# A change to a kernel

A Trainium2 kernel in raw Bass. Each change is traced through the code before it is run; then its result is given, and at the end why.

## The inputs

The reference program's inputs, by name, type and shape:

~~~text
L0_attn_x: float32 [4, 1024, 256]
L0_attn_Wq: float32 [256, 256]
L0_attn_Wk: float32 [256, 256]
L0_attn_Wv: float32 [256, 256]
L0_attn_Wg: float32 [256, 16]
L0_attn_bg: float32 [16]
L0_attn_Wo: float32 [256, 256]
L0_attn_bo: float32 [256]
L0_ffn_gate_w: float32 [8, 256]
L0_ffn_w_gate: float32 [8, 256, 176]
L0_ffn_w_up: float32 [8, 256, 176]
L0_ffn_w_down: float32 [8, 176, 256]
L0_ffn_shgate_w: float32 [256]
L0_ffn_shw_gate: float32 [256, 352]
L0_ffn_shw_up: float32 [256, 352]
L0_ffn_shw_down: float32 [352, 256]
~~~

## The kernel

This version passes the check below. Parts that the changes do not touch are left out, as marked.

~~~python
import concourse.bass as bass
from concourse import mybir
from collections import namedtuple
from contextlib import ExitStack
import numpy as np
F32 = mybir.dt.float32
# ... lines 7 to 12 stand in the diff
B, L, D = 4, 1024, 256
HEADS, DH = 16, 16
E, HE, HS = 8, 176, 352
P = 128
KD = D // P
GT = 4
GN = GT * P
NT = B * L // P
NG = NT // GT
CB = L // P
NR = E + 2
VW = DH + 2
QKV = 3 * D
CG = 32
LN_EPS, DEN_EPS = 1e-5, 1e-6
# ... lines 28 to 34 stand in the diff
REST = HE - P
DUP = 64
ROUND = 12582912.0
# ... lines 38 to 44 stand in the diff
C_ROPE = C_BLOCK + 8 * VW
C_PAR = C_ROPE + CB * 16
C_TOK = C_PAR + 2
# ... lines 48 to 55 stand in the diff
    c[:, C_ID:C_ID + P] = np.eye(P)
    c[:, C_IOTA:C_HALF] = np.arange(SLOTS + 1)
    c[:, C_HALF:C_HALF + GT] = -0.5
    c[:, C_CAUSAL:C_CAUSAL + P] = p[:, None] <= p[None, :]
    c[:, C_ONES:C_ONES + P] = 1.0
    c[:, C_BLOCK:C_BLOCK + 8 * VW] = (p[:, None] // DH) == (np.arange(8 * VW)[None, :] // VW)
    half = DH // 2
    inv = (np.float32(1.0) / np.float32(10000.0) ** (np.arange(half, dtype=np.float32) / np.float32(half))).astype(np.float32)
    ang = (np.arange(L, dtype=np.float32)[:, None] * inv[None, :]).astype(np.float32)
    tab = np.concatenate([np.cos(ang), np.sin(ang)], 1).astype(np.float32)
# ... lines 66 to 75 stand in the diff
            c[q, C_EXP + h * DH:C_EXP + (h + 1) * DH] = 1.0
    return c
def pads():
# ... lines 79 to 84 stand in the diff
    s = list(v.shape)
    s[axis] = n
    return v.broadcast_to(s)
Use = namedtuple("Use", "bank n full")
Norm = namedtuple("Norm", "kind g f slot before xn used")
RINGS = {"feed": dict(T=(0, 1, 2), GU=(3, 4, 5), PY=(6, 7)),
         "experts": dict(T=(0, 1, 2, 3, 4), G=(5, 6, 7)),
         "attend": dict(QK=(5,), V=(6,), T=(7,), F=(5,), O=(4,), W=(0,), D=(1,), B=(2,), R=(3,))}
# ... lines 93 to 96 left out
XN_OF = {"F": (0, 1, 2), "A": (0,), "R": (1, 3), "U": (0, 0, 2, 0, 2, 1, 0, 2)}
# ... lines 98 to 101 left out
class Plan:
    def __init__(self):
        self.steps, self.at, self.norms = [], {}, []
# ... lines 105 to 109 left out
        self.pending, self.unit_key, self.rs, self.xn_last = [], [], {}, {}
# ... lines 111 to 113 left out
    def take(self, key, kind="T"):
# ... lines 115 to 121 left out
    def add(self, name, *a):
        self.steps.append((name, a))
    def norm(self, kind, g, f, slot, last):
        xn = XN_OF[kind][g % len(XN_OF[kind])]
# ... lines 126 to 132 left out
    def xt(self, r, k):
        before = self.norms[r][4]
# ... lines 135 to 139 left out
    def rout(self, r):
        self.take(("rout", r), self.small(r))
        self.add("rout", r)
    def top(self, r):
# ... lines 144 to 146 left out
    def rank(self, r):
        self.take(("rank", r), self.small(r))
        self.add("rank", r)
    def scale(self, r, half):
# ... lines 151 to 181 left out
    def down(self):
        f, g, hf, j, m = self.pending.pop(0)
# ... lines 184 to 200 left out
        for _, s in sorted(sum(lists, []), key=lambda x: x[0]):
# ... lines 202 to 268 left out
    def attention(self, fill):
        begin, early, late, end = {}, {}, {}, {}
        def put(where, tick, step):
            where.setdefault(tick, []).append(step)
# ... lines 273 to 276 left out
            put(early, i - 10, lambda i=i: (i < GT and self.add("combine", i), self.add("tile_stats", i // GT, i % GT)))
        for g in range(NG):
# ... lines 279 to 283 left out
            for k in range(KD):
                put(late, first - 5 + k, lambda r=r, k=k: (self.take(("xt", r[0], k)), self.add("xt", r[0], k)))
                put(early, first - 4 + k, lambda r=r, k=k: self.add("xt_low", r[0], k))
            put(late, first - 3, lambda r=r, g=g: self.beta(r[0], g))
            put(late, first - 2, lambda g=g: self.decay(g))
            put(end, first - 3, lambda g=g: self.add("beta_tanh", g))
            put(early, first - 2, lambda g=g: self.add("beta_decay", g))
            put(begin if g < NG - 1 else late, first - 1 - g // (NG - 1), lambda g=g: self.add("decay_copy", g))
        for g in range(1, NG):
            put(late, 4 * g - 15, lambda g=g: self.add("sum", 0, g, 0))
            put(late, 4 * g - 13, lambda g=g: self.add("sum", 0, g, 1))
        for i in range(NT):
            if i < GT:
# ... lines 297 to 303 stand in the diff
                     (late, 12), (early, 13), (late, 13), (early, 14))
            if g == NG - 3:
                where = ((early, 6), (end, 6), (early, 7), (late, 7), (early, 8), (late, 8), (end, 8), (early, 9), (early, 9), (late, 9),
                         (late, 9), (early, 10), (late, 10), (early, 11))
            if g == NG - 2:
                where = ((late, 5), (end, 5), (end, 5), (early, 6), (late, 6), (end, 6), (early, 7), (late, 7), (late, 7), (early, 8),
                         (early, 8), (late, 8), (early, 9), (late, 9))
            for (w, k), s in zip(where, steps):
                put(w, t + k, s)
        again = [self.again(g) for g in range(NG)]
        for (w, k), s in zip(((end, 28), (early, 29), (early, 30)), again[0]):
            put(w, k, s)
        for (w, k), s in zip(((late, 31), (early, 32), (late, 32)), again[1]):
            put(w, k, s)
        self.end = [((0, .5, 1, 4, 5, 7, 8, 11, 12, 13.5, 14, 15, 16, 17), self.later(NG - 1))]
        self.end += [((at, at + 2, at + 3), again[g]) for g, at in ((2, 3), (3, 6), (4, 18), (7, 20), (5, 33))]
        self.last = again[6]
# ... lines 321 to 400 left out
def run(plan, parts):
    for name, a in plan.steps:
        if name in parts:
            parts[name](*a)
def build(nc, x_d, wq_d, wk_d, wv_d, wg_d, bg_d, wo_d, bo_d, gw_d, eg_d, eu_d, ed_d, sgw_d, sg_d, su_d, sd_d, c_d, pad_d, xs_d, y_d, out_d):
    plan = Plan()
    at, units, norms = plan.at, plan.unit_key, [Norm(*n) for n in plan.norms]
    ctx = ExitStack()
    with ctx:
        def sb(name, shape, dt=F32):
            return ctx.enter_context(nc.sbuf_tensor(name, shape, dt))
        def sem(name):
            return ctx.enter_context(nc.semaphore(name))
        X = sb("X", [P, NT, D])
        CN = sb("CN", [P, C_ALL])
        SGU = [sb(f"SGU{k}", [P, 2, KD, HS], F32R) for k in "hl"]
        SD = sb("SD", [P, 3, D])
        EGU = [sb(f"EGU{k}", [P, E, KD, 2 * HE], F32R) for k in "hl"]
        ED = [sb(f"ED{k}", [P, E, D], F32R) for k in "hl"]
        ER = sb("ER", [P, E, D], F32R)
        WP = [sb(f"WP{k}", [P, KD, QKV], F32R) for k in "hl"]
        WO = sb("WO", [P, KD, D])
        WR = sb("WR", [P, KD, CG])
        WG = sb("WG", [P, KD, CG])
# ... lines 425 to 436 stand in the diff
        TOP = sb("TOP", [P, GT, 8])
# ... lines 438 to 445 stand in the diff
        EID = sb("EID", [1, SLOTS], I32)
        ROWI = sb("ROWI", [1, SLOTS], I32)
        PADI = sb("PADI", [1, E], I32)
        EIDB = sb("EIDB", [P, SLOTS])
# ... lines 450 to 452 left out
        SLOTW = 2 * KD * GN
        ZN = 5 * SLOTW
        ZH = ZN + 3 * GT * XW
# ... lines 456 to 462 left out
        def zone(a, b):
            top = [a]
            def part(n, dt=F32):
                x = top[0]
                top[0] += n
                assert top[0] <= b, (top, b)
                return MEM[:, x:x + n] if dt == F32 else MEMR[:, x:x + n]
            return part
        part = zone(0, ZN)
        XT = [[part(KD * GN, F32R).rearrange("p (k n) -> p k n", k=KD) for _ in range(2)] for _ in range(5)]
        part = zone(ZN, ZH)
        XN = [part(GT * XW).rearrange("p (c d) -> p c d", c=GT) for _ in range(3)]
        part = zone(ZH, ZT)
        HU = [part(HALF) for _ in range(3)]
        TH = [part(HALF) for _ in range(2)]
        part = zone(ZS, SIZE)
        STG = [part(QKV) for _ in range(2)]
        part = zone(ZT, ZR)
        CMPE = part(SLOTS * (E - 1)).rearrange("p (j e) -> p j e", e=E - 1)
        CNT, TILES, CUM, SHIFT = (part(E) for _ in range(4))
        DIFF = part(E - 1)
        LINE = part(SLOTS)[0:1]
        UNUSED = part(SLOTS)
# ... lines 486 to 493 stand in the diff
        YS = [part(D) for _ in range(YSD)]
        TE = [part(HE) for _ in range(2)]
        H = [part(2 * P) for _ in range(2)]
        WT = part(SLOTS)
        XGR, HTR = ([[part(D, F32R).rearrange("p (k t) -> p k t", k=2) for _ in range(2)] for _ in range(2)] for _ in range(2))
        part = zone(3 * SLOTW, ZN)
        RC, RT = part(2 * D), part(2 * D)
        QK = [part(2 * D) for _ in range(2)]
        VA = [part(HEADS * VW).rearrange("p (h d) -> p h d", d=VW) for _ in range(3)]
# ... lines 503 to 508 stand in the diff
        EN = part(GT)
        IDEC = [part(GT * HEADS).rearrange("p (c h) -> p c h", c=GT) for _ in range(2)]
        PT = [part(2 * GT).rearrange("p (a c) -> p a c", a=2) for _ in range(2)]
        DN, RD = part(HEADS), part(HEADS)
        part = zone(ZH - GT * XW, ZH)
        QM = [part(4 * P).rearrange("p (a o t) -> p a o t", a=2, o=2) for _ in range(2)]
        part = zone(ZS, SIZE)
        OS = part(4 * P)
        XTR = part(KD * GN).rearrange("p (k n) -> p k n", k=KD)
        part = zone(SLOTW, 2 * SLOTW)
        AM = [part(8 * P).rearrange("p (b i t) -> p b i t", b=2, i=4) for _ in range(2)]
        part = zone(ZH, ZT)
# ... lines 521 to 528 left out
        causal = CN[:, C_CAUSAL:C_CAUSAL + P]
        ones = CN[:, C_ONES:C_ONES + P]
# ... lines 531 to 533 left out
        s_full = [sem(f"bank{k}_full") for k in range(8)]
        s_free = [sem(f"bank{k}_free") for k in range(8)]
        s_hbg = sem("gate_bias_halved")
        s_gates = sem("decay_gates_loaded")
        s_const, s_tables, s_small, s_bo, s_wo = (sem(n) for n in ("const_loaded", "tables_loaded", "router_loaded", "bo_loaded", "wo_loaded"))
        s_x = [sem(f"x{g}_loaded") for g in range(NG)]
        s_first = [sem(f"tile{c}_loaded") for c in range(GT)]
        s_stage = [sem(f"stage{k}_loaded") for k in range(2)]
        s_whi = sem("weight_high")
        s_wlo = [sem(f"stage{k}_split") for k in range(2)]
        s_prep, s_clear = sem("router_cleared"), sem("rest_cleared")
        s_var, s_pow, s_rstd, s_xn, s_xh = sem("var"), sem("pow"), sem("rstd"), sem("xn"), sem("xt_high")
        s_sct = [[sem(f"xn{k}_placed_{h}") for h in range(2)] for k in range(4)]
# ... lines 547 to 553 stand in the diff
        s_ys = [sem(f"y{k}_stored") for k in range(YSD)]
        s_yg = [sem(f"got_{k}") for k in range(2)]
        s_sum = [[sem(f"sum{k}_{g}") for g in range(NG)] for k in range(2)]
        s_cmb, s_boa, s_start = sem("combined"), sem("bo_added"), sem("attend_cleared")
        s_ro, s_rl, s_ex, s_qk, s_vc, s_va = (sem(n) for n in ("rope_sum", "relu", "phi_exp", "qk_ready", "v_copied", "v_scaled"))
        s_dp, s_u, s_dsm, s_av, s_sc, s_mask = (sem(n) for n in ("decay", "state", "state_blocks", "values", "scores", "masked"))
        s_out, s_store = sem("out_ready"), sem("stored")
# ... lines 561 to 568 left out
        def ready(eng, key):
            u = at[key]
            eng.wait_ge(s_full[u.bank], u.full + 1)
            return PS[u.bank]
        def taken(eng, key):
            u = at[key]
            eng.wait_ge(s_free[u.bank], u.n + 1)
        def full(key):
            return s_full[at[key].bank]
        def free(key):
            return s_free[at[key].bank]
# ... lines 580 to 612 left out
        for k, (ld, _) in enumerate(pieces):
# ... lines 614 to 617 left out
        def low_by(k):
            return sum(splits[k % 2:k + 1:2])
# ... lines 620 to 622 left out
        def stored(r, k):
            return 16 * GT * sum(n.kind in "FR" and n.xn == k for n in norms[:r])
        first_unit = min(i for i, k in enumerate(units) if k[1] == 1)
        def f_end(f):
            return 1 + max(i for i, n in enumerate(norms) if n.kind in "FR" and n.f == f)
        norm_f = {(n.f, n.g): i for i, n in enumerate(norms) if n.kind in "FU"}
        norm_a = {n.g: i for i, n in enumerate(norms) if n.kind == "A"}
        def routed(r):
# ... lines 631 to 636 stand in the diff
            return n - n // CB
        def sums(f, g):
            return 16 * (f + (g > 0))
        def y_stores(f, k):
# ... lines 641 to 643 left out
        def _(sp):
            for c in range(GT):
                sp.dma_start(X[:, c:c + 1, :], xt_view[:, c:c + 1, :]).then_inc(s_first[c], 16)
            sp.dma_start(CN[:, 0:C_FIRST], c_d[:, 0:C_FIRST]).then_inc(s_const, 16)
            def load(k):
# ... lines 649 to 659 left out
                if g < NG:
                    sp.dma_start(X[:, g * GT:(g + 1) * GT, :], xt_view[:, g * GT:(g + 1) * GT, :]).then_inc(s_x[g], 16)
# ... lines 662 to 664 left out
                if k == 1:
                    sp.dma_start(CN[:, C_FIRST:C_ALL], c_d[:, C_FIRST:C_ALL]).then_inc(s_tables, 16)
# ... lines 667 to 669 left out
            def slots(f):
# ... lines 671 to 674 left out
                if f == 0:
                    sp.dma_start(xs_d[E * ROWS:E * ROWS + P, :], pad_d[E]).then_inc(s_padw, 16)
            def fetch(f, j):
                if j == 0:
# ... lines 679 to 684 left out
                    sp.wait_ge(s_dn, plan.units_by[f])
# ... lines 686 to 699 left out
            def store(g):
# ... lines 701 to 704 left out
                sp.dma_start(ot_view[:, g * GT:(g + 1) * GT, :], X[:, g * GT:(g + 1) * GT, :]).then_inc(s_store, 16)
            run(plan, {"load": load, "slots": slots, "fetch": fetch, "collect": collect, "store": store})
            sp.wait_ge(s_store, 16 * NG)
        @block.gpsimd
        def _(pool):
# ... lines 710 to 719 left out
            def split(k):
                stage = STG[k % 2]
                for i, (rows, a, b, W, which) in enumerate(pieces[k][1]):
                    if low_engine(k, i) != "pool":
                        continue
                    hi, lo = targets(W, which)
                    pool.wait_ge(s_whi, high_by(k) + i + 1)
# ... lines 727 to 743 stand in the diff
                    pool.wait_ge(s_bo, 16)
                if i % GT == 0:
# ... lines 746 to 753 stand in the diff
                    i = n.g * GT + c
                    pool.indirect_dma_start(out=xs_d, out_offset=bass.IndirectOffsetOnAxis(ap=POSU[:, k, i:i + 1], axis=0),
                                            in_=XN[n.xn][:, c, :], in_offset=None).then_inc(s_sct[n.xn][c // 2], 16)
            def expert_start(f):
# ... lines 758 to 761 left out
                pool.wait_ge(s_dn, plan.units_by[f])
# ... lines 763 to 770 left out
            def sum_(f, g, k):
# ... lines 772 to 780 left out
                pool.dma_start(X[:, g * GT:(g + 1) * GT, :], src, accum_op=ALU.add).then_inc(s_sum[k][g], 16)
            def attend_start():
# ... lines 783 to 785 left out
            def proj(n):
# ... lines 787 to 796 left out
            def state(n):
                taken(pool, ("ds", n))
                u = U[n % 2]
                if n % CB == 0:
                    nc.gpsimd.tensor_tensor(u, DS, block2, ALU.mult).then_inc(s_u, 1)
                else:
                    g, c = (n - 1) // GT, (n - 1) % GT
                    nc.gpsimd.tensor_tensor(u, U[(n - 1) % 2], bc(PT[g % 2][:, :, c], 2, 8 * VW), ALU.mult)
                    nc.gpsimd.tensor_tensor(DS, DS, block2, ALU.mult).then_inc(s_dsm, 1)
# ... lines 806 to 810 left out
        def _(act):
            a = nc.scalar.activation
            def split(k):
# ... lines 814 to 816 left out
                for rows, x, y, W, which in pieces[k][1]:
                    a(targets(W, which)[0], STG[k % 2][0:rows, x:y], ACT.Copy).then_inc(s_whi, 1)
            def scale(r, half):
                n = norms[r]
                if half == 0:
                    if n.kind != "U":
                        act.wait_ge(s_rstd, figures(r) + 1)
                    if n.kind == "U" and n.xn == 2:
                        act.wait_ge(s_sc, 4 * NT)
# ... lines 826 to 829 left out
                if stored(r, n.xn) > 0:
                    act.wait_ge(s_sct[n.xn][half], stored(r, n.xn))
                rs, nb = (RSR[:, n.g * GT:(n.g + 1) * GT], NBR[:, n.g * GT:(n.g + 1) * GT]) if n.kind in "RU" else (RS, NB)
                for c in range(2 * half, 2 * half + 2):
                    last = a(XN[n.xn][:, c, 0:D], X[:, n.g * GT + c, :], ACT.Identity, bias=nb[:, c:c + 1], scale=rs[:, c:c + 1])
                if half == 1:
                    last.then_inc(s_xn, 1)
            def xt(r, k):
                n = norms[r]
                t = ready(act, ("xt", r, k))
                if n.kind == "R":
                    if k == 0 and n.g > 0:
                        ready(act, ("rout", [q for q in range(r) if norms[q].kind == "R"][-1]))
                    a(XTR[:, k, :], t[:, :], ACT.Copy).then_inc(free(("xt", r, k)), 1)
                    return
                if k == 0 and n.before is not None:
                    ready(act, n.before)
                if k == 0 and n.kind == "U" and n.slot == 4:
                    for h in range(2):
                        act.wait_ge(s_sct[3][h], stored(r, 3))
                a(XT[n.slot][0][:, k, :], t[:, :], ACT.Copy).then_inc(s_xh, 1)
            def rout(r):
                t = ready(act, ("rout", r))
                n = norms[r]
                if n.f * NG + n.g > 0:
                    prev = [q for q in range(r) if norms[q].kind in "FR"][-1]
                    ready(act, ("logit", prev))
                a(LT, t[:, 0:P], ACT.Copy).then_inc(free(("rout", r)), 1)
# ... lines 858 to 866 stand in the diff
                if f == 1 and m == first_unit:
                    ready(act, ("wo", NT - 1))
                if m >= 2:
                    taken(act, units[m - 2])
                a(TH[m % 2][0:h, :], t[0:h, 0:HALF], ACT.Silu).then_inc(s_th, 1)
            def expert_x(f, j):
                t = ready(act, ("xg", f, j))
                if j >= 2:
                    ready(act, ("g", f, j - 2))
                a(XGR[j % 2][0][:, :, :], t[:, 0:D].rearrange("p (k t) -> p k t", k=KD), ACT.Copy).then_inc(s_xgh, 1)
            def expert_up(f, j):
# ... lines 878 to 880 left out
                a(TE[j % 2], t[:, 0:HE], ACT.Silu).then_inc(s_te, 1)
            def expert_turn(f, j):
# ... lines 883 to 885 left out
                a(HTR[j % 2][0][:, :, :], t[:, 0:D].rearrange("p (k t) -> p k t", k=2), ACT.Copy).then_inc(s_hth, 1)
            def expert_down(f, j):
# ... lines 888 to 892 left out
                a(YS[j % YSD], t[:, 0:D], ACT.Copy, scale=WT[:, j:j + 1]).then_inc(free(("y", f, j)), 1)
            def beta_tanh(g):
# ... lines 895 to 899 left out
                a(BT, t[:, 0:P], ACT.Tanh, bias=HBG[:, 0:1], scale=0.5).then_inc(free(("beta", g)), 1)
            def proj(n):
# ... lines 902 to 906 left out
                a(VA[n % 3][:, :, 0:DH], t[:, 0:D].rearrange("p (h d) -> p h d", h=HEADS), ACT.Copy).then_inc(free(("v", n)), 1)
                taken(act, ("v", n))
                act.sem_inc(s_vc, 1)
            def phi_exp(n):
                act.wait_ge(s_ro, n + 1)
                a(RT, RC, ACT.Relu, scale=-1.0).then_inc(s_rl, 1)
                act.wait_ge(s_rl, n + 1)
                a(RT, RT, ACT.Exp, scale=-1.0).then_inc(s_ex, 1)
            def turn(n):
# ... lines 916 to 926 left out
                last.then_inc(free(("turn", n)), 1)
            def state(n):
                t = ready(act, ("ds", n))
                act.wait_ge(s_u, states(n))
                a(DS, t[:, 0:16 * VW].rearrange("p (a n) -> p a n", a=2), ACT.Copy).then_inc(free(("ds", n)), 1)
            def o_copy(n):
                act.wait_ge(s_av, 2 * n + 2)
                if n >= 1:
                    ready(act, ("back", n - 1))
                a(OS, PS[at["o", n].bank], ACT.Copy).then_inc(free(("o", n)), 1)
            def wo_turn(n):
                t = ready(act, ("wo_turn", n))
# ... lines 939 to 945 stand in the diff
        def _(dve):
            v = nc.vector
            v.memset(WR[:, :, :], 0.0).then_inc(s_prep, 1)
            v.memset(WG[:, :, :], 0.0).then_inc(s_prep, 1)
            v.memset(HBG[:, :], 0.0).then_inc(s_prep, 1)
            def settle():
                dve.drain()
            def split(k):
                stage = STG[k % 2]
                for i, (rows, a, b, W, which) in enumerate(pieces[k][1]):
                    if low_engine(k, i) != "dve":
                        continue
# ... lines 958 to 994 stand in the diff
                t = PS[at["xt", r, k].bank]
# ... lines 996 to 1038 stand in the diff
                dve.wait_ge(s_th, m + 1)
                if m >= 3:
                    dve.wait_ge(s_dn, m - 2)
                v.tensor_tensor(HU[m % 3][0:h, :], t[0:h, HALF:2 * HALF], TH[m % 2][0:h, :], ALU.mult).then_inc(free(("gu", f, g, hf, j)), 1)
            def shared_add(f, g, hf, m):
                i = g * GT + 2 * hf
                dve.wait_ge(s_dn, m + 1)
                t = PS[at["py", f, g, hf].bank]
                if f == 1 and g >= SHARED_LAST and hf == 0:
                    dve.wait_ge(s_sum[1][g], sums(1, g))
                settle()
                for c in range(2):
                    last = v.scalar_tensor_tensor(X[:, i + c, :], t[:, c * D:(c + 1) * D], SGC[:, i + c:i + c + 1], X[:, i + c, :], ALU.mult, ALU.add)
                last.then_inc(free(("py", f, g, hf)), 1)
# ... lines 1053 to 1072 stand in the diff
                v.tensor_tensor_scan(CUM, TILES, TILES, 0.0, ALU.add, ALU.max)
                settle()
                v.tensor_tensor(SHIFT, CUM, TILES, ALU.subtract)
                v.tensor_scalar(UNUSED, iota[:, 0:SLOTS], CUM[:, E - 1:E], None, ALU.is_ge)
                settle()
                v.scalar_tensor_tensor(OFFS[:, :], iota[:, 0:SLOTS], 2.0 * P, UNUSED, ALU.mult, ALU.mult)
                v.scalar_tensor_tensor(SHIFT, iota[:, 0:E], float(ROWS // P), SHIFT, ALU.mult, ALU.subtract)
                settle()
                v.tensor_tensor(CMPE, bc(iota[:, 0:SLOTS], 2, E - 1), bc(CUM[:, 0:E - 1], 1, SLOTS), ALU.is_ge)
                v.tensor_tensor(DIFF, SHIFT[:, 1:E], SHIFT[:, 0:E - 1], ALU.subtract)
                settle()
# ... lines 1084 to 1088 left out
                v.tensor_reduce(LINE, CMPE[0:1], AX.X, ALU.add)
                settle()
                v.scalar_tensor_tensor(LINE, LINE, SHIFT[0:1, 0:1], iota[0:1, 0:SLOTS], ALU.add, ALU.add)
                settle()
                v.scalar_tensor_tensor(LINE, UNUSED[0:1], float(E * ROWS), LINE, ALU.mult, ALU.add)
                settle()
                v.tensor_scalar(ROWI[:, :], LINE, float(E * ROWS // P), float(P), ALU.min, ALU.mult).then_inc(s_eid, 1)
            def expert_x(f, j):
                dve.wait_ge(s_xgh, f * SLOTS + j + 1)
                t = PS[at["xg", f, j].bank]
                v.tensor_tensor(XGR[j % 2][1][:, :, :], t[:, 0:D].rearrange("p (k t) -> p k t", k=KD), XGR[j % 2][0][:, :, :].bitcast(F32),
# ... lines 1100 to 1108 stand in the diff
                dve.wait_ge(s_te, f * SLOTS + j + 1)
                if j == 0:
                    dve.wait_ge(s_pads, f + 1)
# ... lines 1112 to 1120 stand in the diff
                v.tensor_tensor(HTR[j % 2][1][:, :, :], t[:, 0:D].rearrange("p (k t) -> p k t", k=2), HTR[j % 2][0][:, :, :].bitcast(F32),
                                ALU.subtract).then_inc(free(("ht", f, j)), 1)
            def combine(i):
                dve.wait_ge(s_yg[i % 2], 16 * (i // 2 + 1))
                for k in range(2):
                    settle()
                    last = v.tensor_tensor(X[:, i, :], YG[i % 2][:, k], X[:, i, :], ALU.add)
                last.then_inc(s_cmb, 1)
            def store(g):
                if g >= SHARED_LAST:
                    settle()
                    v.sem_inc(s_out, 1)
            def attend_start():
                dve.wait_ge(s_gates, 16 * (KD + GT))
                v.tensor_scalar(HBG[:, :], HBG[:, :], 0.5, None, ALU.mult).then_inc(s_hbg, 1)
            def beta_decay(g):
# ... lines 1137 to 1143 left out
                v.tensor_scalar(EN, CN[:, C_OWN:C_OWN + GT], DP[:, P - 1:P], None, ALU.mult).then_inc(s_dp, 1)
            def decay_copy(g):
# ... lines 1146 to 1151 left out
                v.reciprocal(IDEC[g % 2], t[:, 0:P].rearrange("p (c h) -> p c h", c=GT)[:, :, 0:HEADS]).then_inc(free(("decay", g)), 1)
            def proj(n):
# ... lines 1154 to 1164 left out
                v.tensor_tensor(rt[:, :, 1, :], t[:, :, 0, :], sin, ALU.mult).then_inc(free(("qk", n)), 1)
# ... lines 1166 to 1170 left out
            def mask(n, h):
# ... lines 1172 to 1174 left out
                v.tensor_tensor(AM[h], SCORES[:, 2 * h:2 * h + 2], bc(bc(causal, 1, 4), 1, 2), ALU.mult).then_inc(s_mask, 1)
            def attend(n):
                g, c = n // GT, n % GT
                o = ready(dve, ("back", n)).rearrange("p (h d) -> p h d", d=32)
                v.scalar_tensor_tensor(DN, IDEC[g % 2][:, c, :], DEN_EPS, o[:, :, DH], ALU.mult, ALU.add)
                settle()
                v.reciprocal(RD, DN)
                settle()
                v.tensor_tensor(Y, o[:, :, 0:DH], bc(RD, 2, DH), ALU.mult).then_inc(free(("back", n)), 1)
# ... lines 1184 to 1193 stand in the diff
            mm = nc.tensor.matmul
            PASSES = ((0, 0), (0, 1), (1, 0))
            def split_done(k):
                pe.wait_ge(s_wlo[k % 2], low_by(k))
            def xt(r, k):
                t = fresh(pe, ("xt", r, k))
                if k == 0:
                    pe.wait_ge(s_xn, r + 1)
                for c in range(GT):
                    last = nc.tensor.transpose(t[:, c * P:(c + 1) * P], XN[norms[r].xn][:, c, k * P:(k + 1) * P], ident)
                last.then_inc(full(("xt", r, k)), 1)
            def rout(r):
# ... lines 1206 to 1211 left out
                xt = [XTR] if n.kind == "R" else [x.bitcast(F32) for x in XT[n.slot]]
# ... lines 1213 to 1219 left out
                last.then_inc(full(("rout", r)), 1)
            def logit(r):
                t = fresh(pe, ("logit", r))
                taken(pe, ("rout", r))
                nc.tensor.transpose(t[:, 0:P], LT, ident).then_inc(full(("logit", r)), 1)
            def gate_up(f, g, slot, hf, j, m):
# ... lines 1226 to 1240 left out
                last.then_inc(full(key), 1)
            def down(f, g, hf, j, m):
                h = HJ[j]
                t = PS[at["py", f, g, hf].bank]
                if j == 0:
                    fresh(pe, ("py", f, g, hf))
                if m == 0:
                    pe.wait_ge(s_sd, 32)
                taken(pe, units[m])
                for c in range(2):
                    last = mm(t[:, c * D:(c + 1) * D], HU[m % 3][0:h, c * P:(c + 1) * P], SD[0:h, j, :],
                              start=j == 0 and c == 0, stop=j == 2, skip_group_check=True)
                last.then_inc(s_dn, 1)
            def rank(r):
                t = fresh(pe, ("rank", r))
                n = norms[r]
# ... lines 1257 to 1268 stand in the diff
                for k in range(KD):
                    last = nc.tensor.transpose(t[:, k * P:(k + 1) * P], XG[j % XGD][:, k * P:(k + 1) * P], ident)
                last.then_inc(full(("xg", f, j)), 1)
            ids = {}
            def expert_up(f, j):
# ... lines 1274 to 1286 left out
                last.then_inc(full(("g", f, j)), 1)
            def expert_turn(f, j):
# ... lines 1289 to 1292 left out
                last.then_inc(full(("ht", f, j)), 1)
            def expert_down(f, j):
# ... lines 1295 to 1302 left out
                mm(o, ht[1][0:DUP + REST, 1, :], ER[0:DUP + REST, bass.ds(e, 1), :], start=False, stop=True).then_inc(full(("y", f, j)), 1)
            def beta(r, g):
# ... lines 1305 to 1316 left out
                last.then_inc(full(("beta", g)), 1)
            def decay(g):
# ... lines 1319 to 1324 left out
                last.then_inc(full(("decay", g)), 1)
            def proj(n):
# ... lines 1327 to 1330 left out
                for key, n0, n1 in ((("qk", n), 0, 2 * D), (("v", n), 2 * D, 3 * D)):
# ... lines 1332 to 1337 left out
                    last.then_inc(full(key), 1)
            def turn(n):
# ... lines 1340 to 1343 left out
                last.then_inc(full(("turn", n)), 1)
# ... lines 1345 to 1357 left out
            def state(n):
# ... lines 1359 to 1364 left out
                last.then_inc(full(("ds", n)), 1)
# ... lines 1366 to 1386 left out
            def back(n):
# ... lines 1388 to 1393 left out
                last.then_inc(full(("back", n)), 1)
            def wo_turn(n):
# ... lines 1396 to 1402 left out
                last.then_inc(full(("wo_turn", n)), 1)
            def wo(n):
# ... lines 1405 to 1410 left out
                last.then_inc(full(("wo", n)), 1)
# ... lines 1412 to 1439 left out
~~~

## The check

Each version is built for the chip and then run in the instruction-level simulator with its race detector on. The run must end, and the outputs must be finite and agree with the reference within bounds. A version can fail by a data race, a semaphore race, a deadlock, NaN or inf, wrong values, a read of memory that it has not written, or a refusal by the build. The simulator fills memory that was never written with NaN and refuses most reads of bytes that still belong to an earlier tile.

## Change 1, to the kernel above

~~~diff
--- before.py
+++ after.py
@@ -7,6 +7,7 @@
 F32R = mybir.dt.float32r
 U32 = mybir.dt.uint32
 I32 = mybir.dt.int32
+BF16 = mybir.dt.bfloat16
 ALU = mybir.AluOpType
 ACT = mybir.ActivationFunctionType
 AX = mybir.AxisListType
@@ -28,7 +29,7 @@
 BETA_MIN, BETA_MAX = 0.8, 0.9995
 SLOTS = 2 * NT + E - 1
 ROWS = B * L + P
-XW = D + 4
+XW = D + 3
 YROWS = 2 * B * L + 2 * P * SLOTS
 HALF = GN // 2
 HJ = (P, P, HS - 2 * P)
@@ -38,7 +39,9 @@
 C_ID = 0
 C_IOTA = C_ID + P
 C_HALF = C_IOTA + SLOTS + 1
-C_FIRST = C_HALF + GT
+C_RESET = C_HALF + GT
+C_BASE = C_RESET + E * (GT + 1)
+C_FIRST = C_BASE + E
 C_CAUSAL = C_FIRST
 C_ONES = C_CAUSAL + P
 C_BLOCK = C_ONES + P
@@ -48,8 +51,7 @@
 C_OWN = C_TOK + NT
 C_EXP = C_OWN + GT
 C_ROW = C_EXP + 2 * P
-C_PAD = C_ROW + E
-C_ALL = C_PAD + E
+C_ALL = C_ROW + E
 def constants():
     c = np.zeros((P, C_ALL), np.float32)
     p = np.arange(P)
@@ -66,10 +68,11 @@
     c[:, C_ROPE:C_ROPE + CB * 16] = tab.reshape(CB, P, 16).transpose(1, 0, 2).reshape(P, CB * 16)
     c[:, C_PAR] = (p // DH) % 2 == 0
     c[:, C_PAR + 1] = (p // DH) % 2 == 1
-    c[:, C_TOK:C_TOK + NT] = 2 * (np.arange(NT)[None, :] * P + p[:, None])
+    c[:, C_RESET:C_BASE] = np.arange(E * (GT + 1)) % (GT + 1) > 0
+    c[0, C_BASE:C_BASE + E] = np.arange(E) * ROWS - 1
+    c[:, C_TOK:C_TOK + NT] = 2 * (np.arange(NT)[None, :] * P + p[:, None]) + 0.5
     c[:, C_OWN:C_OWN + GT] = (p[:, None] // 32) == np.arange(GT)[None, :]
     c[:, C_ROW:C_ROW + E] = np.arange(E) * ROWS - 1
-    c[:, C_PAD:C_PAD + E] = np.arange(E) * ROWS
     for q in range(P):
         if q % 32 < HEADS:
             h = q % 32
@@ -79,6 +82,7 @@
     c = np.zeros((E + 1, P, XW), np.float32)
     c[:, :, D] = 2 * B * L + 2 * P * np.arange(E + 1)[:, None] + 2 * np.arange(P)[None, :]
     c[E, :, D] = 2 * B * L + 2 * np.arange(P)
+    c[:, :, D] += 0.5
     return c
 def bc(ap, axis, n):
     v = ap.unsqueeze(axis)
@@ -297,7 +301,8 @@
                 put(late, i - 11, lambda i=i: self.add("collect", i))
             put(late, i - 2, lambda i=i: self.add("bias", i))
         for i in range(NT):
-            put(late, i + 2, lambda i=i: self.add("late_stats", i // GT, i % GT))
+            put(late, i + 2, lambda i=i: self.add("row_mean", i // GT, i % GT))
+            put(end, i + 2, lambda i=i: self.add("row_variance", i // GT, i % GT))
         for g in range(NG - 1):
             t, steps = 4 * g, self.later(g)
             where = ((early, 6), (end, 6), (late, 7), (early, 8), (early, 9), (early, 10), (late, 10), (early, 11), (late, 11), (begin, 12),
@@ -425,12 +430,14 @@
         BO = sb("BO", [P, D])
         HBG = sb("HBG", [P, 1])
         ST = sb("ST", [P, GT, 6])
-        MV = sb("MV", [P, GT, 2])
+        MV = sb("MV", [P, 2, GT, 2])
         VE = sb("VE", [P, GT])
         NM = sb("NM", [P, GT])
         RS = sb("RS", [P, GT])
         NB = sb("NB", [P, GT])
-        MVR = sb("MVR", [P, GT, 2])
+        SUMR = sb("SUMR", [P, GT])
+        NMR = sb("NMR", [P, 2, GT])
+        VARR = sb("VARR", [P, 2, GT])
         RSR = sb("RSR", [P, NT])
         NBR = sb("NBR", [P, NT])
         LG = sb("LG", [P, GT, NR])
@@ -438,8 +445,6 @@
         IDX = sb("IDX", [P, GT, 8], U32)
         TOPI = sb("TOPI", [P, 2, GT])
         GAP = sb("GAP", [P, GT])
-        TGAP = sb("TGAP", [P, GT])
-        SGT = sb("SGT", [P, GT])
         SGC = sb("SGC", [P, NT])
         POSU = sb("POSU", [P, 2, NT], U32)
         POS = sb("POS", [P, 2, GT])
@@ -486,8 +491,7 @@
         part = zone(ZR, ZS)
         HOT = part(2 * GT * E).rearrange("p (k t e) -> p k t e", k=2, e=E)
         TMP = part(2 * GT * E).rearrange("p (k t e) -> p k t e", k=2, e=E)
-        MX, PB = (part(GT * E).rearrange("p (t e) -> p t e", e=E) for _ in range(2))
-        RUN = [part((GT + 1) * E).rearrange("p (t e) -> p t e", e=E) for _ in range(2)]
+        MEMB, RUN = (part(E * (GT + 1)).rearrange("p (e t) -> p e t", e=E) for _ in range(2))
         LT = part(P)
         part = zone(ZN, ZR)
         XG = [part(XW) for _ in range(XGD)]
@@ -503,6 +507,8 @@
         YG = [part(2 * D).rearrange("p (k d) -> p k d", k=2) for _ in range(2)]
         part = zone(ZN - GT * XW, ZN)
         XN.append(part(GT * XW).rearrange("p (c d) -> p c d", c=GT))
+        part = zone(ZN - GT * XW - D // 2, ZN - GT * XW)
+        SQ = part(D // 2).bitcast(BF16)
         part = zone(ZT, ZR)
         QT, KT = ([part(2 * P).rearrange("p (a t) -> p a t", a=2) for _ in range(2)] for _ in range(2))
         BT, DP = part(P), part(P)
@@ -547,7 +553,7 @@
         s_padr, s_padw = sem("pads_ready"), sem("pads_written")
         s_gap, s_e2, s_hot = sem("gap"), sem("weights_tanh"), sem("members")
         s_th, s_dn, s_sd = sem("gate_silu"), sem("down_done"), sem("down_loaded")
-        s_run = sem("members_summed")
+        s_nm, s_sq, s_row = sem("row_mean"), sem("row_variance"), sem("row_numbers")
         s_pos, s_eid, s_dest = sem("rows_ready"), sem("slots_ready"), sem("destinations")
         s_fetch = [sem(f"fetch{k}_done") for k in range(XGD)]
         s_xgh, s_te, s_hth, s_pads = sem("expert_x_high"), sem("expert_silu"), sem("expert_h_high"), sem("pads_cleared")
@@ -631,6 +637,8 @@
             return sum(n.kind in "FR" for n in norms[:r])
         def figures(r):
             return sum(n.kind != "U" for n in norms[:r])
+        def own(r):
+            return sum(n.kind in "FA" for n in norms[:r])
         def highs(r):
             return sum(n.kind != "R" for n in norms[:r])
         def states(n):
@@ -727,17 +735,21 @@
                     nc.gpsimd.tensor_tensor(lo, stage[0:rows, a:b], hi.bitcast(F32), ALU.subtract).then_inc(s_wlo[k % 2], 1)
             def stats(r):
                 n = norms[r]
-                q = figures(r)
-                pool.wait_ge(s_var, q + 1)
-                rs, nb = RS[:, :], NB[:, :]
                 if n.kind == "R":
-                    rs, nb = RSR[:, n.g * GT:(n.g + 1) * GT], NBR[:, n.g * GT:(n.g + 1) * GT]
+                    pool.wait_ge(s_sq, GT * (n.g + 1))
+                    tiles = slice(n.g * GT, (n.g + 1) * GT)
+                    rs, nb, var, mean, sign = RSR[:, tiles], NBR[:, tiles], VARR[:, n.g % 2, :], NMR[:, n.g % 2, :], 16.0
                 else:
+                    pool.wait_ge(s_var, own(r) + 1)
+                    rs, nb, var, mean, sign = RS[:, :], NB[:, :], MV[:, n.g % 2, :, 1], MV[:, n.g % 2, :, 0], -1.0
                     prev = [i for i in range(r) if norms[i].kind in "FA"]
                     if prev:
                         pool.wait_ge(s_xn, prev[-1] + 1)
+                nc.gpsimd.tensor_scalar(NM[:, :], mean, sign, None, ALU.mult)
+                nc.gpsimd.tensor_scalar(VE[:, :], var, LN_EPS, None, ALU.add).then_inc(s_pow, 1)
+                pool.wait_ge(s_pow, 2 * figures(r) + 1)
                 nc.gpsimd.tensor_tensor(rs, VE[:, :], CN[:, C_HALF:C_HALF + GT], ALU.pow).then_inc(s_pow, 1)
-                pool.wait_ge(s_pow, q + 1)
+                pool.wait_ge(s_pow, 2 * figures(r) + 2)
                 nc.gpsimd.tensor_tensor(nb, NM[:, :], rs, ALU.mult).then_inc(s_rstd, 1)
             def bias(i):
                 if i == 0:
@@ -746,8 +758,14 @@
                     pool.wait_ge(s_xn, norm_a[i // GT] + 1)
                 nc.gpsimd.tensor_tensor(X[:, i, :], X[:, i, :], BO[:, :], ALU.add).then_inc(s_boa, 1)
             def place(r):
-                pool.wait_ge(s_pos, routed(r) + 1)
-                pool.wait_ge(s_xn, r + 1)
+                n = norms[r]
+                q = n.f * NG + n.g
+                tiles = slice(n.g * GT, (n.g + 1) * GT)
+                pool.wait_ge(s_e2, q + 1)
+                nc.gpsimd.tensor_scalar(SGC[:, tiles], SGC[:, tiles], 0.25, 0.25, ALU.mult, ALU.add)
+                nc.gpsimd.tensor_copy(XN[n.xn][:, :, D], CN[:, C_TOK + n.g * GT:C_TOK + (n.g + 1) * GT]).then_inc(s_row, 1)
+                pool.wait_ge(s_row, q + 1)
+                pool.wait_ge(s_pos, q + 1)
             def scatter(r, c):
                 n = norms[r]
                 for k in range(2):
@@ -858,9 +876,22 @@
             def top(r):
                 n = norms[r]
                 q = n.f * NG + n.g
+                t = ready(act, ("logit", r))[:, 0:P].rearrange("p (c e) -> p c e", c=GT)
+                if q > 0:
+                    act.wait_ge(s_hot, q)
+                a(LG[:, :, :], t[:, :, 0:NR], ACT.Copy).then_inc(free(("logit", r)), 1)
+            def weights(r):
+                n = norms[r]
+                q = n.f * NG + n.g
                 act.wait_ge(s_gap, q + 1)
-                a(TGAP[:, :], GAP[:, :], ACT.Tanh, scale=0.5)
-                a(SGT[:, :], LG[:, :, E], ACT.Tanh, scale=0.5).then_inc(s_e2, 1)
+                a(XN[n.xn][:, :, D + 2], GAP[:, :], ACT.Tanh, scale=0.5)
+                a(SGC[:, n.g * GT:(n.g + 1) * GT], LG[:, :, E], ACT.Tanh, scale=0.5).then_inc(s_e2, 1)
+            def row_mean(g, c):
+                taken(act, ("wo", g * GT + c))
+                a(NMR[:, g % 2, c:c + 1], SUMR[:, c:c + 1], ACT.Copy, scale=-1.0 / (16 * D)).then_inc(s_nm, 1)
+            def row_variance(g, c):
+                act.wait_ge(s_nm, g * GT + c + 1)
+                a(SQ, X[:, g * GT + c, :], ACT.Square, bias=NMR[:, g % 2, c:c + 1], scale=1.0 / 16, accum_out=VARR[:, g % 2, c:c + 1]).then_inc(s_sq, 1)
             def gate_up(f, g, slot, hf, j, m):
                 h = HJ[j]
                 t = ready(act, ("gu", f, g, hf, j))
@@ -939,7 +970,7 @@
                 if n >= 1:
                     ready(act, ("wo", n - 1))
                 a(YT, t[:, 0:D].rearrange("p (k t) -> p k t", k=KD), ACT.Copy).then_inc(free(("wo_turn", n)), 1)
-            run(plan, {"split": split, "scale": scale, "xt": xt, "rout": rout, "top": top, "gate_up": gate_up, "state": state, "expert_x": expert_x, "expert_up": expert_up,
+            run(plan, {"split": split, "scale": scale, "xt": xt, "rout": rout, "top": top, "weights": weights, "row_mean": row_mean, "row_variance": row_variance, "gate_up": gate_up, "state": state, "expert_x": expert_x, "expert_up": expert_up,
                        "expert_turn": expert_turn, "expert_down": expert_down, "beta_tanh": beta_tanh, "proj": proj, "phi_exp": phi_exp, "turn": turn,
                        "o_copy": o_copy, "wo_turn": wo_turn})
         @block.vector
@@ -958,37 +989,37 @@
                     hi, lo = targets(W, which)
                     dve.wait_ge(s_whi, high_by(k) + i + 1)
                     v.tensor_tensor(lo, stage[0:rows, a:b], hi.bitcast(F32), ALU.subtract).then_inc(s_wlo[k % 2], 1)
+            def unread(r):
+                prev = [i for i in range(r) if norms[i].kind in "FA"]
+                if len(prev) >= 2:
+                    dve.wait_ge(s_rstd, figures(prev[-2]) + 1)
             def stats(r):
                 n = norms[r]
-                settle()
-                if n.kind == "F":
-                    if n.g > 0:
-                        dve.wait_ge(s_x[n.g], 16)
-                    for c in range(GT):
-                        if r == 0:
-                            dve.wait_ge(s_first[c], 16)
-                        v.bn_stats(ST[:, c, :], X[:, n.g * GT + c, :])
-                    settle()
-                    for c in range(GT):
-                        v.bn_aggr(MV[:, c, :], ST[:, c, :])
-                    settle()
-                if r > 0:
-                    dve.wait_ge(s_rstd, figures(r))
-                mv = MVR if n.kind == "R" else MV
-                v.tensor_scalar(VE[:, :], mv[:, :, 1], LN_EPS, None, ALU.add)
-                v.tensor_scalar(NM[:, :], mv[:, :, 0], -1.0, None, ALU.mult).then_inc(s_var, 1)
+                if n.kind != "F":
+                    return
+                settle()
+                if n.g > 0:
+                    dve.wait_ge(s_x[n.g], 16)
+                for c in range(GT):
+                    if r == 0:
+                        dve.wait_ge(s_first[c], 16)
+                    v.bn_stats(ST[:, c, :], X[:, n.g * GT + c, :])
+                settle()
+                unread(r)
+                for c in range(GT):
+                    last = v.bn_aggr(MV[:, n.g % 2, c, :], ST[:, c, :])
+                last.then_inc(s_var, 1)
             def tile_stats(g, c):
                 settle()
                 if g > 0:
                     dve.wait_ge(s_sum[1][g], sums(0, g))
                 v.bn_stats(ST[:, c, :], X[:, g * GT + c, :])
                 settle()
-                v.bn_aggr(MV[:, c, :], ST[:, c, :])
-            def late_stats(g, c):
-                settle()
-                v.bn_stats(ST[:, c, :], X[:, g * GT + c, :])
-                settle()
-                v.bn_aggr(MVR[:, c, :], ST[:, c, :])
+                if c == 0:
+                    unread(norm_a[g])
+                last = v.bn_aggr(MV[:, g % 2, c, :], ST[:, c, :])
+                if c == GT - 1:
+                    last.then_inc(s_var, 1)
             def xt_low(r, k):
                 n = norms[r]
                 dve.wait_ge(s_xh, highs(r) * KD + k + 1)
@@ -996,43 +1027,26 @@
                 v.tensor_tensor(XT[n.slot][1][:, k, :], t[:, :], XT[n.slot][0][:, k, :].bitcast(F32), ALU.subtract).then_inc(free(("xt", r, k)), 1)
             def top(r):
                 n = norms[r]
-                tiles = slice(n.g * GT, (n.g + 1) * GT)
-                t = ready(dve, ("logit", r))[:, 0:P].rearrange("p (c e) -> p c e", c=GT)
+                taken(dve, ("logit", r))
                 if r == 0:
                     dve.wait_ge(s_const, 16)
-                v.tensor_copy(LG[:, :, :], t[:, :, 0:NR]).then_inc(free(("logit", r)), 1)
-                settle()
                 for c in range(GT):
                     v.max(TOP[:, c, :], LG[:, c, 0:E])
                 settle()
                 v.tensor_tensor(GAP[:, :], TOP[:, :, 1], TOP[:, :, 0], ALU.subtract).then_inc(s_gap, 1)
                 for c in range(GT):
                     v.max_index(IDX[:, c, :], TOP[:, c, :], LG[:, c, 0:E])
+                v.tensor_copy(MEMB[:, :, 0], CN[:, C_BASE:C_BASE + E] if n.g == 0 else RUN[:, :, GT])
                 settle()
                 v.tensor_copy(TOPI[:, :, :].rearrange("p k c -> p c k"), IDX[:, :, 0:2])
+                v.tensor_copy(XN[n.xn][:, :, D + 1], IDX[:, :, 0])
                 settle()
                 v.tensor_tensor(HOT, bc(bc(iota[:, 0:E], 1, GT), 1, 2), bc(TOPI[:, :, :], 3, E), ALU.is_equal)
                 settle()
-                v.tensor_tensor(MX, HOT[:, 0], HOT[:, 1], ALU.add).then_inc(s_hot, 1)
-                run_ = RUN[n.g % 2]
-                if n.g == 0:
-                    v.memset(run_[:, 0, :], 0.0)
-                else:
-                    v.tensor_copy(run_[:, 0, :], RUN[1 - n.g % 2][:, GT, :])
-                for c in range(GT):
-                    settle()
-                    last = v.tensor_tensor(run_[:, c + 1, :], run_[:, c, :], MX[:, c, :], ALU.add)
-                last.then_inc(s_run, 1)
-            def weights(r):
-                n = norms[r]
-                tiles = slice(n.g * GT, (n.g + 1) * GT)
-                dve.wait_ge(s_e2, n.f * NG + n.g + 1)
-                settle()
-                v.tensor_scalar(XN[n.xn][:, :, D + 2], TGAP[:, :], -0.25, 0.25, ALU.mult, ALU.add)
-                v.tensor_scalar(XN[n.xn][:, :, D + 3], TGAP[:, :], 0.5, None, ALU.mult)
-                v.tensor_scalar(SGC[:, tiles], SGT[:, :], 0.25, 0.25, ALU.mult, ALU.add)
-                v.tensor_copy(XN[n.xn][:, :, D], CN[:, C_TOK + n.g * GT:C_TOK + (n.g + 1) * GT])
-                v.tensor_copy(XN[n.xn][:, :, D + 1], TOPI[:, 0, :])
+                v.tensor_tensor(MEMB[:, :, 1:GT + 1].rearrange("p e t -> p t e"), HOT[:, 0], HOT[:, 1], ALU.add)
+                settle()
+                v.tensor_tensor_scan(RUN.rearrange("p e t -> p (e t)"), CN[:, C_RESET:C_BASE], MEMB.rearrange("p e t -> p (e t)"), 0.0,
+                                     ALU.mult, ALU.add).then_inc(s_hot, 1)
             def gate_up(f, g, slot, hf, j, m):
                 h = HJ[j]
                 t = PS[at["gu", f, g, hf, j].bank]
@@ -1053,20 +1067,18 @@
             def place(r):
                 n = norms[r]
                 tiles = slice(n.g * GT, (n.g + 1) * GT)
-                t = ready(dve, ("rank", r))
-                v.tensor_tensor(PB, t[:, 0:GT * E].rearrange("p (t e) -> p t e", e=E), bc(CN[:, C_ROW:C_ROW + E], 1, GT), ALU.add).then_inc(free(("rank", r)), 1)
-                settle()
-                v.tensor_tensor(TMP, HOT, bc(PB, 1, 2), ALU.mult)
+                t = ready(dve, ("rank", r))[:, 0:GT * E].rearrange("p (e t) -> p t e", e=E)
+                v.tensor_tensor(TMP, HOT, bc(t, 1, 2), ALU.mult).then_inc(free(("rank", r)), 1)
                 settle()
                 v.tensor_reduce(POS[:, :, :], TMP, AX.X, ALU.add)
                 settle()
                 v.tensor_copy(POSU[:, :, tiles], POS[:, :, :]).then_inc(s_pos, 1)
             def slots(f):
                 t = ready(dve, ("count", f))
-                v.tensor_copy(CNT, t[:, 0:E]).then_inc(free(("count", f)), 1)
+                v.tensor_scalar(PADI[:, :], t[0:1, 0:E], 1.0, None, ALU.add)
+                v.tensor_tensor(CNT, t[:, 0:E], CN[:, C_ROW:C_ROW + E], ALU.subtract).then_inc(free(("count", f)), 1)
                 settle()
                 v.tensor_scalar(TILES, CNT, 63.5, 1.0 / P, ALU.add, ALU.mult)
-                v.tensor_tensor(PADI[:, :], CNT[0:1], CN[0:1, C_PAD:C_PAD + E], ALU.add)
                 settle()
                 v.tensor_scalar(TILES, TILES, ROUND, -ROUND, ALU.add, ALU.add).then_inc(s_padr, 1)
                 settle()
@@ -1100,9 +1112,9 @@
                                 ALU.subtract).then_inc(free(("xg", f, j)), 1)
                 g = XG[j % XGD]
                 second = SECOND[:, j % 2:j % 2 + 1]
-                v.tensor_scalar(second, g[:, D + 1:D + 2], EIDB[:, j:j + 1], None, ALU.not_equal)
-                settle()
-                v.scalar_tensor_tensor(WT[:, j:j + 1], g[:, D + 3:D + 4], second, g[:, D + 2:D + 3], ALU.mult, ALU.add)
+                v.tensor_scalar(second, g[:, D + 1:D + 2], EIDB[:, j:j + 1], 0.5, ALU.not_equal, ALU.subtract)
+                settle()
+                v.scalar_tensor_tensor(WT[:, j:j + 1], g[:, D + 2:D + 3], second, CN[:, C_HALF:C_HALF + 1], ALU.mult, ALU.subtract)
                 v.scalar_tensor_tensor(DEST[:, j:j + 1], second, OFFS[:, j:j + 1], g[:, D:D + 1], ALU.add, ALU.add).then_inc(s_dest, 1)
             def expert_up(f, j):
                 t = PS[at["g", f, j].bank]
@@ -1112,9 +1124,9 @@
                 if j >= 2:
                     ready(dve, ("ht", f, j - 2))
                 h = H[j % 2]
-                v.tensor_tensor(h[:, 0:P], t[:, HE:HE + P], TE[j % 2][:, 0:P], ALU.mult)
-                v.tensor_tensor(h[:, P:2 * P].rearrange("p (a n) -> p a n", a=2)[:, :, 0:REST], bc(t[:, HE + P:2 * HE], 1, 2),
-                                bc(TE[j % 2][:, P:HE], 1, 2), ALU.mult).then_inc(free(("g", f, j)), 1)
+                v.scalar_tensor_tensor(h[:, 0:P], t[:, HE:HE + P], 0.5, TE[j % 2][:, 0:P], ALU.mult, ALU.mult)
+                v.scalar_tensor_tensor(h[:, P:2 * P].rearrange("p (a n) -> p a n", a=2)[:, :, 0:REST], bc(t[:, HE + P:2 * HE], 1, 2), 0.5,
+                                       bc(TE[j % 2][:, P:HE], 1, 2), ALU.mult, ALU.mult).then_inc(free(("g", f, j)), 1)
             def expert_turn(f, j):
                 dve.wait_ge(s_hth, f * SLOTS + j + 1)
                 t = PS[at["ht", f, j].bank]
@@ -1184,10 +1196,10 @@
             def wo_add(n):
                 t = ready(dve, ("wo", n))
                 dve.wait_ge(s_boa, n + 1)
-                v.tensor_tensor(X[:, n, :], t[:, 0:D], X[:, n, :], ALU.add).then_inc(free(("wo", n)), 1)
-            run(plan, {"split": split, "stats": stats, "xt_low": xt_low, "top": top, "weights": weights, "gate_up": gate_up,
+                v.scalar_tensor_tensor(X[:, n, :], t[:, 0:D], 1.0, X[:, n, :], ALU.mult, ALU.add, accum_out=SUMR[:, n % GT:n % GT + 1]).then_inc(free(("wo", n)), 1)
+            run(plan, {"split": split, "stats": stats, "xt_low": xt_low, "top": top, "gate_up": gate_up,
                        "shared_add": shared_add, "place": place, "slots": slots, "expert_x": expert_x, "expert_up": expert_up,
-                       "expert_turn": expert_turn, "combine": combine, "store": store, "tile_stats": tile_stats, "late_stats": late_stats, "attend_start": attend_start, "beta_decay": beta_decay, "decay_copy": decay_copy, "proj": proj,
+                       "expert_turn": expert_turn, "combine": combine, "store": store, "tile_stats": tile_stats, "attend_start": attend_start, "beta_decay": beta_decay, "decay_copy": decay_copy, "proj": proj,
                        "phi": phi, "mask": mask, "attend": attend, "wo_add": wo_add})
         @block.tensor
         def _(pe):
@@ -1257,12 +1269,11 @@
                 if r == 0:
                     pe.wait_ge(s_tables, 16)
                 pe.wait_ge(s_hot, routed(r) + 1)
-                mm(t[:, 0:GT * E], causal, MX, start=True, stop=False, skip_group_check=True)
-                pe.wait_ge(s_run, routed(r) + 1)
-                mm(t[:, 0:GT * E], ones, RUN[n.g % 2][:, 0:GT, :], start=False, stop=True, skip_group_check=True).then_inc(full(("rank", r)), 1)
+                mm(t[:, 0:GT * E], causal, MEMB[:, :, 1:GT + 1], start=True, stop=False, skip_group_check=True)
+                mm(t[:, 0:GT * E], ones, RUN[:, :, 0:GT], start=False, stop=True, skip_group_check=True).then_inc(full(("rank", r)), 1)
             def count(f):
                 t = fresh(pe, ("count", f))
-                mm(t[:, 0:E], ones, RUN[(NG - 1) % 2][:, GT, :], start=True, stop=True).then_inc(full(("count", f)), 1)
+                mm(t[:, 0:E], ones, RUN[:, :, GT], start=True, stop=True).then_inc(full(("count", f)), 1)
             def expert_x(f, j):
                 t = fresh(pe, ("xg", f, j))
                 pe.wait_ge(s_fetch[j % XGD], 16 * (f * len(range(j % XGD, SLOTS, XGD)) + j // XGD + 1))
~~~

### Trace

1. Hunks in order.
 - BF16 is added. XW goes 260 → 259.
 - C_RESET (40 columns) and C_BASE (8) enter the first constant load, C_PAD goes, and token and pad numbers gain 0.5.
 - The plan runs `row_mean` and `row_variance` instead of `late_stats`.
 - MV is doubled. SUMR, NMR and VARR are new. MVR, TGAP and SGT go.
 - MEMB and a single RUN replace MX, PB and two RUNs. SQ is new.
 - s_nm, s_sq and s_row replace s_run, and `own(r)` is new.
 - Pool `stats` computes NM and VE. Pool `place` rescales SGC, writes XN column D and drops its s_xn wait.
 - ACT gains `top`, `weights`, `row_mean` and `row_variance`.
 - DVE: `unread`, a scan in `top`, no `weights`, new `place`, `slots`, `expert_x` and `expert_up` arithmetic, and accum_out in `wo_add`.
 - PE `rank` and `count` read MEMB and RUN.

2. Layout. QM needs 2·512 = 1024 floats in GT·XW = 1036, so it fits. SLOTW = 2048 and ZN = 10240. XN[3] is 9204..10240 and SQ is 9076..9204. VA ends at 6144+1024+1024+864 = 9056, and YG runs 9056..10080. SQ therefore overlaps YG[0] and XT[4][0]. Collects into YG in attention are combined at ticks −10..−7, before tile 0 can reach `wo`, and SQ is first written at tick 2. XT[4] also covers VA and XN[3]. ACT's `xt` for a U norm in slot 4 waits `stored(r, 3)`. If R7 is among those norms, its `scale` sits behind all 32 row_variances on the same FIFO; the order of norms is left out. No fault is visible.

3. Rank arithmetic. The reset mask is 0 at t = 0 and 1 afterwards, so RUN[e,0] = MEMB[e,0] and RUN[e,t] adds tiles before and including t−1. At g = 0 the base e·4224−1 is on partition 0 only, and the ones-matmul sums partitions, so it counts once. At g = 3 MEMB[:,:,0] takes RUN[:,:,GT], a per-partition carry. `count` gives count + e·4224 − 1; subtracting C_ROW leaves the count, and adding 1 gives PADI. Values stay below 2^15. The "(e t)" order matches in `rank` and `place`. This agrees with the old numbers.

4. Single RUN and MEMB. Can DVE `top(r+1)` overwrite them while PE `rank(r)` reads? DVE `place(r)` reads HOT, which is also single, so it must stand before `top(r+1)` on DVE, and it begins `ready(dve, ("rank", r))`. Closed by that line.

5. LG and GAP. ACT `top` waits s_hot ≥ q before overwriting LG; the scan that increments it follows max_index and two drains. DVE reads LG after `taken(dve, ("logit", r))`. DVE rewrites GAP in `top(r+1)` after ACT `top(r+1)`, which stands behind ACT `weights(r)`. The Trainium skill's PSUM page calls ScalarE's queue strict FIFO. Both buffers hold.

6. XN columns for the scatter: D from Pool (s_row), D+1 from DVE (before s_pos, with drains between), D+2 from ACT (s_e2). The dropped s_xn wait is implied: s_e2 comes after s_gap, which comes after the logit, which comes after PE `xt` waited s_xn ≥ r+1. All three columns are covered.

7. Statistics. For r = 0 Pool waits s_var ≥ 1, then VE brings s_pow to 1 and pow brings it to 2; for q = 7 the values are 15 and 16. MV[g%2] is reused after `unread` waits for s_rstd of two FA norms back: A0 waits F6, both in half 0. For R, NMR = −sum/4096 and NM = 16·NMR = −mean. VARR = Σ((x−m)/16)² = variance for D = 256. NMR half g%2 is rewritten at tick 4g+10, after `scale(R,g)` near tick 7, which waited s_rstd. SUMR[n%4] is rewritten only after ACT `wo_turn(n+4)`, which falls behind `row_mean(n)`. The accumulator itself is fp32; only the discarded SQ is bf16.

8. Expert weights. `second` is ±0.5. WT = th·second + 0.5, and h is halved, which gives the old 0.25 ∓ 0.25·th. DEST = ±0.5 + offset + 2·token + 0.5, an integer as before. Pad rows now have WT = 0.5, but `pads()` leaves their features zero, so their product is zero. The values hold.

9. SGC. Who writes it, and who reads it? ACT: `a(SGC[:, ...], LG[:, :, E], ACT.Tanh, scale=0.5).then_inc(s_e2, 1)`. Pool: `nc.gpsimd.tensor_scalar(SGC[:, tiles], SGC[:, tiles], 0.25, 0.25, ...)`. DVE `shared_add` reads `SGC[:, i + c:i + c + 1]` after `dve.wait_ge(s_dn, m + 1)`. Before the change DVE itself wrote SGC in `weights`, so its queue and `settle()` served. Now the last writer is Pool, and s_row is waited only by Pool.

10. Is there an indirect path from Pool to DVE? For f = 0, g = 0, `scale(F,3)` reuses XN[0] and waits s_sct[0], which Pool's scatter feeds after the rescale. PE `xt(3)` follows that, so a `shared_add` placed late enough is covered. A later Pool `stats` through s_rstd can serve in the same way.
 For g = 7, Pool runs `stats(F,7)` before `place(F,7)`, so s_rstd does not cover it. No later F norm exists. The next norm that uses s_sct[1] or s_rstd is an attention norm, which needs the expert sums. `down(0,7,..)` on PE waits HU and the PY bank, neither of them a direct product of Pool after `place`.

11. Could `shared_add(0,7)` fall after the experts? RINGS gives PY and GU banks only to "feed", and Pool `expert_start(f)` and SP's `fetch` wait `s_dn` ≥ `plan.units_by[f]`; if that count holds group 7's downs, they come first and Pool then waits on PE, the wrong direction. The bodies that place units, and PE `gate_up`'s waits, are left out; but those lines are unchanged and cannot name s_row.

12. Consequence. If nothing in the left-out lines orders them, DVE may read SGC columns 28..31 before, during or after Pool's in-place rescale. The read would then also be unordered with a write whose early reading would give the raw tanh, so values could be wrong too. In time Pool has probably finished, since ranks and downs take longer, but a race detector judges by ordering.

13. Weighing. Ranks, rows, weights, statistics and buffer reuse trace sound. The one open access is DVE's read of SGC after Pool's rescale, with no semaphore found from Pool to DVE for the last group of the first layer. The hidden plan order is the main doubt. The forecast is a data race reported on SGC.

Verdict before the run: it fails with a data race (chance of passing: 30 in 100).

### Result

The version failed with a data race.

~~~text
RaceCondition: Single-core race (core 0)
WRITE(SGC) without proper synchronization with prior op READ(SGC) which is DVE instruction #62, but this WRITE is only synchronized with DVE instructions through #60.
Prior Instruction I-8268 : DVE TensorScalarPtr out=[dt.float32@X_set:[[8192, 128], [1, 256]]] in=[dt.float32@PSA_set+3072:[[4096, 128], [1, 256]], dt.float32@SGC_set:[[32, 128], [1, 1]], dt.float32@X_set:[[8192, 128], [1, 256]]] op0=AluOpType.mult reverse0=False op1=AluOpType.add reverse1=False apply_transpose=False is_tensor_scalar_addr=False is_scalar_tensor_tensor=True is_tensor_tensor_scan=False negate_second_output=False 
Current Instruction I-2703 :  PL TensorScalarPtr wait:S[weights_tanh]>=1 out=[dt.float32@SGC_set:[[32, 128], [1, 4]]] in=[dt.float32@SGC_set:[[32, 128], [1, 4]], 0.25, 0.25] op0=AluOpType.mult reverse0=False op1=AluOpType.add reverse1=False apply_transpose=False is_tensor_scalar_addr=False is_scalar_tensor_tensor=False is_tensor_tensor_scan=False negate_second_output=False 
~~~

## Trying a fix

Step 9 found this access; step 10's possible cover for group 0 did not hold. DVE #62 reads SGC column 0; Pool, synchronized only through #60, then rescales columns 0..3. DVE must rescale itself after s_e2, since awaiting Pool's likely later `place` could deadlock.

~~~diff
--- before.py
+++ after.py
@@ -761,7 +761,5 @@
                 n = norms[r]
                 q = n.f * NG + n.g
-                tiles = slice(n.g * GT, (n.g + 1) * GT)
                 pool.wait_ge(s_e2, q + 1)
-                nc.gpsimd.tensor_scalar(SGC[:, tiles], SGC[:, tiles], 0.25, 0.25, ALU.mult, ALU.add)
                 nc.gpsimd.tensor_copy(XN[n.xn][:, :, D], CN[:, C_TOK + n.g * GT:C_TOK + (n.g + 1) * GT]).then_inc(s_row, 1)
                 pool.wait_ge(s_row, q + 1)
@@ -1058,4 +1056,8 @@
                 i = g * GT + 2 * hf
                 dve.wait_ge(s_dn, m + 1)
+                if hf == 0:
+                    dve.wait_ge(s_e2, f * NG + g + 1)
+                    tiles = slice(g * GT, (g + 1) * GT)
+                    v.tensor_scalar(SGC[:, tiles], SGC[:, tiles], 0.25, 0.25, ALU.mult, ALU.add)
                 t = PS[at["py", f, g, hf].bank]
                 if f == 1 and g >= SHARED_LAST and hf == 0:
~~~

The wait on s_e2 orders ACT's tanh before DVE's rescale, and the `settle()` already in `shared_add` orders the rescale before both reads. Pool no longer touches SGC. The old kernel wrote SGC in DVE's `weights`, so that plan step likely precedes `shared_add` and the wait cannot close a cycle. The half order, hf 0 before hf 1, is assumed. A second fault behind the first, in statistics or scratch overlap, remains the larger risk. Chance of passing: 77 in 100.

The patched version failed with a data race.

~~~text
RaceCondition: Single-core race (core 0)
WRITE(NM) without proper synchronization with prior op READ(NM) which is Pool instruction #283, but this WRITE is only synchronized with Pool instructions through #282.
Prior Instruction I-3486 :  PL TensorTensor wait:S[pow]>=24 out=[dt.float32@NB_set:[[4, 128], [1, 4]]] in=[dt.float32@NM_set:[[4, 128], [1, 4]], dt.float32@RS_set:[[4, 128], [1, 4]]] op=AluOpType.mult  update:S[rstd]++1
Current Instruction I-3497 :  PL TensorScalarPtr wait:S[row_variance]>=4 out=[dt.float32@NM_set:[[4, 128], [1, 4]]] in=[dt.float32@NMR_set:[[8, 128], [1, 4]], 16] op0=AluOpType.mult reverse0=False op1=AluOpType.bypass reverse1=False apply_transpose=False is_tensor_scalar_addr=False is_scalar_tensor_tensor=False is_tensor_tensor_scan=False negate_second_output=False 
~~~

### A second try, on top of the first

The SGC race is gone, and another race that it hid now shows. In Pool `stats`, #283 reads NM for `nb` after s_pow ≥ 24, so it is norm figure 11, and signs s_rstd. The current write, after s_sq ≥ 4, is NM for R0, figure 12. Pool is synchronized with itself only through #282, the pow. The F and A branch waits s_xn, whose `scale` waited s_rstd; the R branch has no such wait. The change set this off by moving NM onto Pool: DVE `stats` formerly waited `figures(r)` on s_rstd before writing it. An A norm behind an R norm may have the same gap, so this try gives Pool that wait for every kind. VE is covered by the second s_pow wait.

~~~diff
--- before.py
+++ after.py
@@ -746,4 +746,6 @@
                     if prev:
                         pool.wait_ge(s_xn, prev[-1] + 1)
+                if figures(r) > 0:
+                    pool.wait_ge(s_rstd, figures(r))
                 nc.gpsimd.tensor_scalar(NM[:, :], mean, sign, None, ALU.mult)
                 nc.gpsimd.tensor_scalar(VE[:, :], var, LN_EPS, None, ALU.add).then_inc(s_pow, 1)
~~~

Each `stats` raises s_rstd once, so `figures(r)` counts exactly the earlier reads of NM, and Pool issued them earlier itself; no cycle can form. The s_pow counts stay as they are. SQ and the NMR halves look covered, because `row_variance` waits the later s_nm. The remaining risk is a further hidden race in the attention statistics, SUMR or the second layer, whose plan order is left out. Chance of passing: 76 in 100.

The patched version passed the check.

The pass confirms that both named races are gone; each patch's run cleared its own pair. The patched version was not run on a chip. The patch cures, but returns SGC's rescale to DVE. By the Trainium skill's GPSIMD page a Q7 core starts the next Pool instruction when its own share of the last one is done, and both NM accesses cover the same 128 partitions, so the second wait may answer the check alone. "DVE must" is false: ACT could rescale after waiting `s_e2`, with another semaphore for DVE. "every kind" is too wide: s_xn already covers F behind F. The later s_nm does not cover Pool's read of NMR; that rests on `scale` waiting s_rstd and on the plan order. "likely later `place`", "likely precedes `shared_add`" (and with it "cannot close a cycle") and the half order guessed at left-out lines.

## Why change 1 failed

The rule: two accesses to the same bytes, one of them a write, must be ordered, and in the order that the values need. The first message names Pool's write with no order after DVE's earlier read; here the read has to follow the rescale. Before the change DVE wrote SGC itself, in `weights`, so its own queue and `settle()` protected the read.

The same rule decides the second fault, on one engine: the check takes Pool's queue order alone as no order, so to pass it Pool's write must be ordered by a wait or an explicit drain after its own earlier product.

A chip could read the wrong gate too (not run): the Trainium skill's architecture page calls unsynchronised concurrent access to the same memory a real hazard.

The trace in hindsight. The forecast was right. Step 9 decided it: Pool is the last writer of SGC, and DVE does not wait on s_row, which follows the rescale.

Steps 10, 12 and 13 missed the place. "SGC columns 28..31" and "the last group of the first layer": the reported pair is in group 0. Step 12's "Pool has probably finished" speaks of group 7, which the run does not settle; in the reported pair the read preceded Pool's write. Step 10 let group 0 through on "placed late enough", a plan order that is left out; the result settles that it was not.

Step 7 did not look at the rewriting of NM, which Pool does for an R norm with no wait on the earlier `nb` product. Step 13's "The one open access", and its word that statistics "trace sound", are therefore false: the first try's run shows that the check needed that wait too.

Step 1's "ACT gains `top`" is false: ACT had a `top`, whose body changes. Step 3's "below 2^15" is false: 7·4224 − 1 + 4096 can reach 33663, still exact in fp32. Step 5's "two drains": four `settle()` calls lie between max_index and the scan.

Steps 2, 7 and 11 lean on left-out lines.

To carry over. When a write of a buffer moves from the engine that reads it to another engine, find for every group the wait, direct or through other engines, that puts the read after the new last write. When scratch moves to another engine, look also for the wait that ordered its rewriting after the last read.
